# A change to a kernel

A Trainium2 kernel in raw Bass. Each change is traced through the code before it is run; then its result is given, and at the end why.

## The inputs

From the reference program:

~~~python
kernel_name = 'mk_xattn_ffn_d2_seqx_r4_3a98b7'
~~~

The reference program's inputs, by name, type and shape:

~~~text
x: float32 [4, 512, 512]
ctx_2048: float32 [4, 512, 512]
mask_BxS2_bk0: bool [4, 512]
L0_ffn_gate_w: float32 [1408, 512]
L0_ffn_up_w: float32 [1408, 512]
L0_ffn_down_w: float32 [512, 1408]
L0_ffn_gate_s: float32 [1408]
L0_ffn_up_s: float32 [1408]
L0_ffn_down_s: float32 [512]
L1_ffn_w_gate: float32 [2048, 512]
L1_ffn_w_up: float32 [2048, 512]
L1_ffn_w_down: float32 [512, 2048]
~~~

## The kernel

This version passes the check below. Parts that the changes do not touch are left out, as marked.

~~~python
import concourse.bass as bass
from concourse import mybir
from contextlib import ExitStack
T, D, B, S2 = 2048, 512, 4, 512
I0, I1 = 1408, 2048
P = 128
NT = T // P
TPB = NT // B
KD = D // P
C0, C1 = I0 // P, I1 // P
FP8_MAX, ACT_FLOOR, W_FLOOR = 448.0, 1e-4, 1e-6
Q_EPS, LN_EPS = 1e-5, 1e-5
ROUND_INT = 1.5 * 2.0 ** 23
ROUND_E4M3 = 1.5 * 2.0 ** 20
E4M3_LEAST = 2.0 ** -6
EXPONENT = 0x7F800000
MASKED = -1e30
ISQ_D, ISQ_I1 = float(D) ** -0.5, float(I1) ** -0.5
SM_SCALE = float(D) ** -0.5
def fused_blocks(nc, x, ctx_t, ctx_n, mask, gate_t, up_t, down_t, gate_s, up_s, down_s,
                 wg_t, wu_t, wd_t, had512, had128, eye, half, out):
    fp32, bf16, fp16 = mybir.dt.float32, mybir.dt.bfloat16, mybir.dt.float16
    i32, u8 = mybir.dt.int32, mybir.dt.uint8
    ALU = mybir.AluOpType
    ACT = mybir.ActivationFunctionType
    AX = mybir.AxisListType
    RMAX, RADD = bass.bass_isa.ReduceOp.max, bass.bass_isa.ReduceOp.add
    with ExitStack() as ctx:
        def sb(name, shape, dt=fp32):
            return ctx.enter_context(nc.sbuf_tensor(name, shape, dt))
        def sem(name):
            return ctx.enter_context(nc.semaphore(name))
        X = sb("X", [P, NT, D])
# ... lines 34 to 50 left out
        valid = sb("valid", [P, B])
        wabs = sb("wabs", [P, 3, NT])
        wsum = sb("wsum", [P, 3])
        wtot = sb("wtot", [P, 3])
# ... lines 55 to 62 left out
        KB = 256
        arena = sb("arena", [P, 161 * KB])
        def cut(kb, words, dt=fp32):
            a = arena[:, int(kb * KB):int(kb * KB) + words]
            return a if dt == fp32 else a.bitcast(dt)
# ... lines 68 to 84 left out
        hl = cut(93, 2816, fp16).rearrange("p (c m) -> p c m", c=C0)
        xhT = cut(104, 1024, fp16).rearrange("p (k m) -> p k m", k=KD)
        xlT = cut(108, 1024, fp16).rearrange("p (k m) -> p k m", k=KD)
        b_xn = [cut(112 + 2 * t, 512) for t in range(4)]
        b_sil = [cut(120 + 2 * u, 512) for u in range(2)]
        b_h = [cut(124 + 2 * u, 512) for u in range(2)]
# ... lines 91 to 102 left out
        HA = [cut(82 + 8 * u, 2048) for u in range(2)]
        HB = cut(98, 2048)
        HC = [cut(106 + 8 * u, 2048) for u in range(2)]
        hT = cut(122, 2048).rearrange("p (c m) -> p c m", c=C1)
        Y = cut(130, 2048)
# ... lines 108 to 121 left out
        ps = ctx.enter_context(nc.psum_tensor("ps", [P, 8, 512], fp32))
        def bank(i):
            return ps[:, i, :]
        def bank4(i):
            return ps[:, i, :].rearrange("p (k m) -> p k m", k=4)
        x_in = [sem(f"x_in{e}") for e in range(B)]
        cT_in, const_in, row_in, had_in = [sem(f"cT_in{e}") for e in range(B)], sem("const_in"), sem("row_in"), sem("had_in")
        w0_in, c_round, c_pround = sem("w0_in"), sem("c_round"), sem("c_pool_round")
        w1a_in = [sem("w1a_in0"), sem("w1a_in1")]
        w1a_done = sem("w1a_done")
# ... lines 132 to 137 left out
        for g in "abcd":
            st_step[g], st_rstd[g] = sem(g + "_stat"), sem(g + "_rstd")
        a_xn_r, a_smalls, a_v_r, a_round, a_xdq_r, a_tp, a_xT_r, a_mm, a_add = (
            sem("a_" + n) for n in ("xn_ready", "smalls", "v_ready", "rounding", "xdq_ready", "transposed", "xT_ready", "product", "added"))
        b_xn_r, b_tp, b_xh_r, b_xl_r, b_gu, b_sil_r, b_h_r, b_hh_r, b_hl_r, b_dn, b_scaled, b_add = (
            sem("b_" + n) for n in ("xn_ready", "transposed", "xh_ready", "xl_ready", "gate_up", "silu", "hidden", "hid_hi", "hid_lo", "down", "scaled", "added"))
        ctx2_in = sem("ctx2_in")
        c_xn_r, c_tp, c_xT_r, c_sc, c_neg, c_p_r, c_ptp, c_pT_r, c_ro, c_norm, c_add = (
            sem("c_" + n) for n in ("xn_ready", "transposed", "xT_ready", "scores", "neg_max", "probs", "probs_transposed", "pT_ready", "readout", "norm", "added"))
        d_xn_r, d_tp, d_xh_r, d_xl_r, d_f, d_fsm, d_fr, d_q_r, d_qtp, d_qT_r, d_gu, d_sil_r, d_h_r = (
            sem("d_" + n) for n in ("xn_ready", "transposed", "xh_ready", "xl_ready", "fwht", "front_smalls", "front_rounded", "q_ready", "q_transposed", "qT_ready", "gate_up", "silu", "hidden"))
# ... lines 149 to 154 left out
        def tile_of(t, j):
            return t[:, bass.ds(j, 1), :].rearrange("p a d -> p (a d)")
        def wait(eng, s, v):
            if not isinstance(v, int) or v > 0:
                eng.wait_ge(s, v)
        def tiles(eng, body, lead, lag):
            first = lag + 2 + lag % 2
            end = NT - lead - (NT - lead) % 2
            for k in range(-lead, first):
                body(k, k % 2)
            with eng.Fori(first // 2, end // 2) as pair:
                for u in range(2):
                    body(2 * pair + u, u)
            for k in range(end, NT + lag):
                body(k, k % 2)
        def blocks(t, e):
            return t[:, e, :, :].rearrange("p k (n m) -> p (k n) m", m=P)
        def flat(t, e):
            return t[:, e, :, :].rearrange("p k m -> p (k m)")
        def spread(t, e):
            return t[:, e, :].unsqueeze(2).to_broadcast([P, 16, P])
        def on(j):
            return not isinstance(j, int) or 0 <= j < NT
        block = ctx.enter_context(nc.Block())
        w1_src = [w.rearrange("(k p) i -> p k i", p=P) for w in (wg_t, wu_t)] + [wd_t.rearrange("(c p) n -> p c n", p=P)]
        def w1_chunk(n):
            if n < 8:
                return w1_src[n // 4][:, n % 4, :]
            return w1_src[2][:, 4 * (n - 8):4 * (n - 8) + 4, :]
        @block.sync
        def _(sp):
            for e in range(B):
                sp.dma_start(ctxT[:, e, :, :], ctx_t[e].rearrange("(k p) m -> p k m", p=P)).then_inc(cT_in[e], 16)
                sp.dma_start(X[:, TPB * e:TPB * e + TPB, :], x_v[:, TPB * e:TPB * e + TPB, :]).then_inc(x_in[e], 16)
                if e == 0:
                    for dst, src in ((I32[:, :], eye), (mhalf[:, :], half)):
# ... lines 191 to 193 left out
            for dst, src in ((gs[:, :], gate_s), (us[:, :], up_s), (ds_row[:, :], down_s), (cut(156, 512).bitcast(i32)[0:1, :], mask)):
                sp.dma_start(dst, src).then_inc(row_in, 16)
            def w1a_load(k):
                if k >= 2:
                    sp.wait_ge(w1a_done, 3 * (k - 1))
                for i in range(2):
                    sp.dma_start(w1a[k % 2][:, i, :], w1_src[i][:, k // 4, D * (k % 4):D * (k % 4) + D]).then_inc(w1a_in[k % 2], 16)
                sp.dma_start(w1a[k % 2][:, 2, :], w1_src[2][:, k, :]).then_inc(w1a_in[k % 2], 16)
            for k in range(NT):
                w1a_load(k)
            sp.wait_ge(a_add, NT)
            sp.wait_ge(bc_sb, 2)
            for n in range(12):
                if n >= 2:
                    sp.wait_ge(w1_done, n - 1)
                elif n == 0:
                    sp.wait_ge(w1a_done, 3 * NT)
                sp.dma_start(w1raw[n % 2], w1_chunk(n)).then_inc(w1_in[n % 2], 16)
            sp.wait_ge(w1_done, 12)
            for e in range(B):
                if e == 1:
                    sp.wait_ge(b_add, NT)
                if e:
                    sp.wait_ge(ctx2_in, 32 * e)
                for t, src in enumerate((ctx_t, ctx_n)):
                    sp.dma_start(ctxs[:, B - 1 - e, t, :, :], src[e].rearrange("(k p) m -> p k m", p=P)).then_inc(ctx2_in, 16)
            for j in range(0, NT, TPB):
                sp.wait_ge(d_add, j + TPB)
                sp.dma_start(out_v[:, j:j + TPB, :], X[:, j:j + TPB, :]).then_inc(out_done, 16)
            sp.wait_ge(out_done, 16 * B)
        @block.gpsimd
        def _(pool):
            def root(g, j, u):
                pool.wait_ge(st_step[g], 4 * j + 4)
                nc.gpsimd.tensor_tensor(rstd[:, u, :], ve[:, u, :], mhalf[:, :], ALU.pow).then_inc(st_rstd[g], 1)
            def maxima(e):
                pool.wait_ge(c_amax, e + 1)
                nc.gpsimd.partition_all_reduce(cmxa[:, e, :], cmx[:, e, :], P, RMAX).then_inc(c_all, 1)
            def context_rounding(e, step):
                n = 3 * (e - 1)
                if step == 0:
                    pool.wait_ge(wdq_r, e)
                    pool.wait_ge(c_step, 7 * e + 7)
                    nc.gpsimd.tensor_tensor(flat(wdq, e), flat(wdq, e), flat(ctxT, e), ALU.add).then_inc(c_pround, 1)
                elif step == 1:
                    pool.wait_ge(c_pround, 2 * e - 1)
                    nc.gpsimd.tensor_tensor(flat(wdq, e), flat(wdq, e), flat(ctxT, e), ALU.subtract).then_inc(c_pround, 1)
                else:
                    pool.wait_ge(c_pround, 2 * e)
                    nc.gpsimd.tensor_tensor(blocks(wdq, e), blocks(wdq, e), spread(csd, e), ALU.mult).then_inc(wdq_r, 1)
            pool.wait_ge(const_in, 32)
            maxima(0)
            for j in range(NT):
                if 3 <= j < B + 2:
                    maxima(j - 2)
                root("a", j, j % 2)
                if j == 3:
                    for dst, src in ((gW, gate_t.rearrange("(k p) i -> p k i", p=P)), (uW, up_t.rearrange("(k p) i -> p k i", p=P)),
                                     (dW, down_t.rearrange("(c p) n -> p c n", p=P))):
                        pool.dma_start(dst, src).then_inc(w0_in, 16)
                if 3 <= j < 12:
                    context_rounding((j - 3) // 3 + 1, (j - 3) % 3)
            pool.wait_ge(prep, 1)
            nc.gpsimd.partition_all_reduce(wtot[:, :], wsum[:, :], P, RADD).then_inc(prep, 1)
            tiles(pool, lambda k, u: on(k) and root("b", k, u), 0, 0)
            tiles(pool, lambda k, u: on(k) and root("c", k, u), 0, 0)
            def butterfly(j, u, s):
                src, dst = (HA[u], HB, HA[u], HB)[s], (HB, HA[u], HB, HC[u])[s]
                if s == 0:
                    pool.wait_ge(d_h_r, 4 * j + 4)
                wait(pool, d_bf, 4 * j + s)
                wait(pool, d_bfs, 4 * j + s)
                if s == 3:
                    wait(pool, d_htp, 4 * j - 4)
                a, b = (t.rearrange("p (a t w) -> p a t w", t=2, w=P << s) for t in (src, dst))
                nc.gpsimd.tensor_tensor(b[:, :, 1, :], a[:, :, 0, :], a[:, :, 1, :], ALU.subtract).then_inc(d_bfs, 1)
            def d_body(k, u):
                if on(k - 1):
                    butterfly(k - 1, 1 - u, 0)
                if on(k + 2):
                    root("d", k + 2, u)
                if on(k - 1):
                    for s in range(1, 4):
                        butterfly(k - 1, 1 - u, s)
            tiles(pool, d_body, 2, 1)
        def bf_bank(i):
            return ps[:, i, :].bitcast(bf16).rearrange("p (c m) -> p c m", c=8)
        qT_bank = ps[:, 4, 0:256].bitcast(bf16).rearrange("p (k m) -> p k m", k=KD)
        def used(c, n):
            return n - 1 if c >= 2 else (n, n - 2)[c]
        @block.scalar
        def _(act):
            def a_body(k, u):
                if on(k + 1):
                    w = 1 - u
                    act.wait_ge(a_smalls, 5 * (k + 1) + 5)
                    wait(act, a_round, 4 * k)
                    for b in range(KD):
                        nc.scalar.activation(a_v[w][:, b * P:b * P + P], a_xn[w][:, b * P:b * P + P], ACT.Copy,
                                             scale=a_sm[:, w, 3, b:b + 1]).then_inc(a_v_r, 1)
                if on(k):
                    act.wait_ge(a_round, 4 * k + 4)
                    wait(act, a_tp, k - 1)
                    for b in range(KD):
                        nc.scalar.activation(a_xdq[u][:, b * P:b * P + P], a_q[u][:, b * P:b * P + P], ACT.Copy,
                                             scale=a_sm[:, u, 4, b:b + 1]).then_inc(a_xdq_r, 1)
                    act.wait_ge(a_tp, k + 1)
                    wait(act, a_mm, k - 1)
                    nc.scalar.activation(a_xT[u], bank4(u), ACT.Copy).then_inc(a_xT_r, 1)
                    act.wait_ge(w1a_in[u], 48 * (k // 2) + 48 if isinstance(k, int) else 24 * (k - u) + 48)
                    for i in range(3):
                        nc.scalar.activation(w1a[u][:, i, :], w1a[u][:, i, :], ACT.Abs,
                                             accum_out=wabs[:, i, bass.ds(k, 1)]).then_inc(w1a_done, 1)
            tiles(act, a_body, 1, 0)
            def b_evac(g, t):
                act.wait_ge(b_tp, 4 * g + t + 1)
                if t == 0:
                    wait(act, b_gu, C0 * g)
                nc.scalar.activation(xhT[:, :, t * P:t * P + P], bank4(4 + t % 2), ACT.Copy).then_inc(b_xh_r, 1)
            def b_high(g, c):
                act.wait_ge(b_h_r, C0 * g + c + 1)
                if c == 0:
                    wait(act, b_dn, 4 * g)
                nc.scalar.activation(hh[:, c, :], b_h[c % 2], ACT.Copy).then_inc(b_hh_r, 1)
            def b_group(g, last):
                for c in range(C0):
                    n = C0 * g + c
                    act.wait_ge(b_gu, n + 1)
                    wait(act, b_h_r, used(c, n))
                    nc.scalar.activation(b_sil[c % 2], bank(2 * (c % 2)), ACT.Silu, scale=gs[:, c:c + 1]).then_inc(b_sil_r, 1)
                    if c >= 1:
                        b_high(g, c - 1)
                b_high(g, C0 - 1)
                if not last:
                    for t in range(4):
                        b_evac(g + 1, t)
            act.wait_ge(a_add, NT)
            act.wait_ge(row_in, 64)
            for t in range(4):
                b_evac(0, t)
            b_group(0, False)
            with act.Fori(1, 3) as g:
                b_group(g, False)
            b_group(3, True)
            def c_body(k, u):
                w = 1 - u
                if on(k + 1):
                    act.wait_ge(c_tp, k + 2)
                    wait(act, c_sc, k)
                    nc.scalar.activation(c_xT[w], bank4(w), ACT.Copy).then_inc(c_xT_r, 1)
                if on(k - 1):
                    act.wait_ge(c_ptp, k)
                    wait(act, c_ro, k - 2)
                    nc.scalar.activation(c_pT[w], bank4(4 + w), ACT.Copy).then_inc(c_pT_r, 1)
                if on(k):
                    act.wait_ge(c_neg, 2 * k + 2)
                    wait(act, c_ptp, k - 1)
                    wait(act, c_norm, 2 * k - 2)
                    nc.scalar.activation(c_p[u], bank(2 + u), ACT.Exp, bias=c_sm[:, u, 1:2], scale=SM_SCALE,
                                         accum_out=c_sm[:, u, 2:3]).then_inc(c_p_r, 1)
            act.wait_ge(b_add, NT)
            act.wait_ge(w1_done, 12)
            tiles(act, c_body, 1, 1)
            def d_silu(k, u, n):
                i = 4 * k + n
                act.wait_ge(d_gu, i + 1)
                wait(act, d_h_r, i - 1)
                nc.scalar.activation(d_sil[n % 2], bank(2 * (n % 2)), ACT.Silu, scale=f_sm[:, u, 4:5]).then_inc(d_sil_r, 1)
            def d_body(k, u):
                w = 1 - u
                front, mid, back, out_part = on(k + 1), on(k), on(k - 2), on(k - 3)
                if front:
                    act.wait_ge(d_tp, k + 2)
                    wait(act, d_f, k + 1)
                    nc.scalar.activation(d_xh, bank4(4), ACT.Copy).then_inc(d_xh_r, 1)
                if mid:
                    d_silu(k, u, 0)
                if out_part:
                    for n in range(2):
                        act.wait_ge(d_yqtp, 2 * (k - 3) + n + 1)
                        if n == 0:
# ... lines 375 to 378 left out
                if back:
                    for n in range(4):
                        act.wait_ge(d_htp, 4 * (k - 2) + n + 1)
                        if n == 0:
                            wait(act, d_y, 4 * (k - 2))
                        nc.scalar.activation(hT[:, 4 * n:4 * n + 4, :], bank4(6 + n % 2), ACT.Copy).then_inc(d_hT_r, 1)
                if mid:
                    d_silu(k, u, 2)
# ... lines 387 to 402 left out
                if back:
# ... lines 404 to 406 left out
                    for i in range(2):
                        nc.scalar.activation(yr[:, 1024 * i:1024 * i + 1024], Y[:, 1024 * i:1024 * i + 1024], ACT.Copy,
                                             bias=ROUND_INT, scale=y_sm[:, u, 7:8]).then_inc(d_yr, 1)
            act.wait_ge(c_add, NT)
            tiles(act, d_body, 1, 3)
        @block.vector
        def _(dve):
            V = nc.vector
            def stats(g, j, u):
                s = st_step[g]
                wait(dve, s, 4 * j - 4)
                wait(dve, st_rstd[g], j - 1)
                V.bn_stats(bn[:, u, :], tile_of(X, j)).then_inc(s, 1)
                dve.wait_ge(s, 4 * j + 1)
                V.memset(carrier[:, u:u + 1], 0.0).then_inc(s, 1)
                V.bn_aggr(mv[:, u, :], bn[:, u, :]).then_inc(s, 1)
                dve.wait_ge(s, 4 * j + 3)
                V.tensor_scalar(ve[:, u, :], mv[:, u, 1:2], LN_EPS, None, ALU.add).then_inc(s, 1)
            def norm(g, j, u, dst, ready):
                dve.wait_ge(st_rstd[g], j + 1)
                V.tensor_scalar(dst, tile_of(X, j), mv[:, u, 0:1], rstd[:, u, :], ALU.subtract, ALU.mult).then_inc(ready, 1)
            dve.wait_ge(const_in, 32)
            V.tensor_copy(I16[:, :], I32[:, :]).then_inc(eye16, 1)
            def context_scales(e):
                n = 7 * e
                dve.wait_ge(cT_in[e], 16)
                V.tensor_reduce(cmx[:, e, :], blocks(ctxT, e), AX.X, ALU.max, apply_absolute_value=True).then_inc(c_amax, 1)
                dve.wait_ge(c_all, e + 1)
                V.tensor_scalar(csafe[:, e, :], cmxa[:, e, :], W_FLOOR, None, ALU.max).then_inc(c_step, 1)
                dve.wait_ge(c_step, n + 1)
                V.reciprocal(cinv[:, e, :], csafe[:, e, :]).then_inc(c_step, 1)
                V.tensor_scalar(csd[:, e, :], csafe[:, e, :], 1.0 / FP8_MAX, None, ALU.mult).then_inc(c_step, 1)
                dve.wait_ge(c_step, n + 3)
                V.tensor_scalar(cinv[:, e, :], cinv[:, e, :], FP8_MAX, None, ALU.mult).then_inc(c_step, 1)
            def context_grid(e):
                n = 7 * e + 4
                dve.wait_ge(c_step, n)
                V.tensor_tensor(blocks(wdq, e), blocks(ctxT, e), spread(cinv, e), ALU.mult).then_inc(c_step, 1)
                dve.wait_ge(c_step, n + 1)
                grid = flat(ctxT, e)
                V.tensor_scalar(grid.bitcast(i32), flat(wdq, e).bitcast(i32), EXPONENT, None, ALU.bitwise_and).then_inc(c_step, 1)
                dve.wait_ge(c_step, n + 2)
                V.tensor_scalar(grid, grid, E4M3_LEAST, ROUND_E4M3, ALU.max, ALU.mult).then_inc(c_step, 1)
# ... lines 450 to 453 left out
            dve.wait_ge(c_round, 1)
            V.tensor_tensor(flat(wdq, 0), flat(wdq, 0), flat(ctxT, 0), ALU.subtract).then_inc(c_round, 1)
            dve.wait_ge(c_round, 2)
            V.tensor_tensor(blocks(wdq, 0), blocks(wdq, 0), spread(csd, 0), ALU.mult).then_inc(wdq_r, 1)
# ... lines 458 to 463 left out
                dve.wait_ge(a_smalls, n + 1)
                V.tensor_scalar(safe, a, ACT_FLOOR, None, ALU.max).then_inc(a_smalls, 1)
                dve.wait_ge(a_smalls, n + 2)
                V.reciprocal(inv, safe).then_inc(a_smalls, 1)
                V.tensor_scalar(back, safe, 1.0 / FP8_MAX, None, ALU.mult).then_inc(a_smalls, 1)
                dve.wait_ge(a_smalls, n + 4)
                V.tensor_scalar(to8, inv, FP8_MAX, None, ALU.mult).then_inc(a_smalls, 1)
            def a_rounding(j, u):
                n = 4 * j
                dve.wait_ge(a_v_r, 4 * j + 4)
                wait(dve, a_round, n)
                V.tensor_scalar(a_pow.bitcast(i32), a_v[u].bitcast(i32), EXPONENT, None, ALU.bitwise_and).then_inc(a_round, 1)
                dve.wait_ge(a_round, n + 1)
                V.tensor_scalar(a_grid, a_pow, E4M3_LEAST, ROUND_E4M3, ALU.max, ALU.mult).then_inc(a_round, 1)
                dve.wait_ge(a_round, n + 2)
                V.tensor_tensor(a_t, a_v[u], a_grid, ALU.add).then_inc(a_round, 1)
                dve.wait_ge(a_round, n + 3)
                wait(dve, a_xdq_r, 4 * j - 4)
                V.tensor_tensor(a_q[u], a_t, a_grid, ALU.subtract).then_inc(a_round, 1)
            def a_body(k, u):
                w = 1 - u
                if isinstance(k, int) and 1 <= k < B:
                    context_scales(k)
                    context_grid(k)
                if isinstance(k, int) and 1 < k <= B:
                    dve.wait_ge(x_in[k - 1], 16)
                if on(k + 2):
                    stats("a", k + 2, u)
                if on(k):
                    a_rounding(k, u)
                if on(k + 1):
                    wait(dve, a_v_r, 4 * k)
                    wait(dve, a_xdq_r, 4 * k)
                    norm("a", k + 1, w, a_xn[w], a_xn_r)
                    a_scales(k + 1, w)
                if on(k - 2):
                    dve.wait_ge(a_mm, k - 1)
                    V.tensor_tensor(tile_of(X, k - 2), tile_of(X, k - 2), bank(2 + u), ALU.add).then_inc(a_add, 1)
            dve.wait_ge(x_in[0], 16)
            tiles(dve, a_body, 2, 2)
            V.memset(one_f[:, :], 1.0).then_inc(prep0, 1)
            V.memset(one_bf[:, :], 1.0).then_inc(prep0, 1)
            dve.wait_ge(row_in, 64)
            V.tensor_reduce(vrow[:, :], mrow[:, :].rearrange("p (e m) -> p e m", e=B), AX.X, ALU.max).then_inc(prep0, 1)
            V.tensor_scalar(mbias[:, :], mrow[:, :], 1.0, -MASKED, ALU.subtract, ALU.mult).then_inc(prep0, 1)
            dve.wait_ge(bc_ps, 1)
            V.tensor_copy(ds_bc[:, :], bank(7)).then_inc(bc_sb, 1)
            V.tensor_copy(valid[:, :], bank(6)[:, 0:B]).then_inc(bc_sb, 1)
            dve.wait_ge(w1a_done, 3 * NT)
            V.tensor_reduce(wsum[:, :], wabs[:, :, :], AX.X, ALU.add).then_inc(prep, 1)
            dve.wait_ge(prep, 2)
            V.tensor_scalar(wscale[:, :], wtot[:, :], 1.0 / (D * I1), Q_EPS, ALU.mult, ALU.max).then_inc(prep, 1)
            dve.wait_ge(prep, 3)
            V.tensor_scalar(thr[:, :], wscale[:, :], 0.5, None, ALU.mult).then_inc(prep, 1)
            V.tensor_scalar(nthr[:, :], wscale[:, :], -0.5, None, ALU.mult).then_inc(prep, 1)
            def b_stats(g, t):
                stats("b", 4 * g + t, t % 2)
            def b_norm(g, t):
                wait(dve, b_tp, 4 * g + t - 3)
                norm("b", 4 * g + t, t % 2, b_xn[t], b_xn_r)
            def b_low(g, t):
                j = 4 * g + t
                dve.wait_ge(b_xh_r, j + 1)
                V.tensor_tensor(xlT[:, :, t * P:t * P + P], bank4(4 + t % 2), xhT[:, :, t * P:t * P + P],
                                ALU.subtract).then_inc(b_xl_r, 1)
            def h_low(g, c):
                dve.wait_ge(b_hh_r, C0 * g + c + 1)
                if c == 0:
                    wait(dve, b_dn, 4 * g)
                V.tensor_tensor(hl[:, c, :], b_h[c % 2], hh[:, c, :], ALU.subtract).then_inc(b_hl_r, 1)
            def round_weights(n, u, i):
                dve.wait_ge(w1_in[u], (n - u) * 8 + 16)
                wait(dve, w1_done, n - 1)
                V.tensor_scalar(b_mark[u], w1raw[u], nthr[:, bass.ds(i, 1)], None, ALU.is_lt).then_inc(w1_mark, 1)
                dve.wait_ge(w1_mark, n + 1)
                V.scalar_tensor_tensor(W1[:, bass.ds(n, 1), :].rearrange("p a w -> p (a w)"), w1raw[u], thr[:, bass.ds(i, 1)],
                                       b_mark[u], ALU.is_gt, ALU.subtract).then_inc(w1_done, 1)
            def b_group(g, last):
                for c in range(C0):
                    n = C0 * g + c
                    dve.wait_ge(b_sil_r, n + 1)
                    wait(dve, b_hl_r, used(c, n))
                    V.scalar_tensor_tensor(b_h[c % 2], bank(2 * (c % 2) + 1), us[:, c:c + 1], b_sil[c % 2],
                                           ALU.mult, ALU.mult).then_inc(b_h_r, 1)
                    if c >= 1:
                        h_low(g, c - 1)
                    if not last:
                        if c in (1, 3, 5, 7):
                            b_stats(g + 1, c // 2)
                        if c in (2, 4, 6, 8):
                            b_norm(g + 1, c // 2 - 1)
                            round_weights(4 * g + c // 2 - 1, (c // 2 - 1) % 2, g)
                h_low(g, C0 - 1)
                if not last:
                    for t in range(4):
                        b_low(g + 1, t)
                for t in range(4):
                    j = 4 * g + t
                    dve.wait_ge(b_dn, j + 1)
                    wait(dve, b_add, j - 1)
                    V.tensor_tensor(b_tmp[t % 2], bank(6 + t % 2), ds_bc[:, :], ALU.mult).then_inc(b_scaled, 1)
                    dve.wait_ge(b_scaled, j + 1)
                    V.tensor_tensor(tile_of(X, j), tile_of(X, j), b_tmp[t % 2], ALU.add).then_inc(b_add, 1)
            dve.wait_ge(a_add, NT)
            dve.wait_ge(bc_sb, 2)
            dve.wait_ge(prep, 5)
            for t in range(4):
                b_stats(0, t)
                b_norm(0, t)
            for t in range(4):
                b_low(0, t)
            b_group(0, False)
            with dve.Fori(1, 3) as g:
                b_group(g, False)
            b_group(3, True)
            def c_body(k, u):
                w = 1 - u
                if on(k + 2):
                    stats("c", k + 2, u)
                if on(k - 1):
                    dve.wait_ge(c_p_r, k)
                    wait(dve, c_add, k - 2)
                    V.reciprocal(c_sm[:, w, 3:4], c_sm[:, w, 2:3]).then_inc(c_norm, 1)
                    e = (k - 1) // 4
                    dve.wait_ge(c_norm, 2 * k - 1)
                    V.tensor_tensor(c_sm[:, w, 4:5], c_sm[:, w, 3:4], valid[:, bass.ds(e, 1)], ALU.mult).then_inc(c_norm, 1)
                if on(k + 2):
                    wait(dve, c_tp, k + 1)
                    norm("c", k + 2, u, c_xn[u], c_xn_r)
                if on(k):
                    dve.wait_ge(c_sc, k + 1)
                    wait(dve, c_p_r, k - 1)
                    V.tensor_reduce(c_sm[:, u, 0:1], bank(2 + u), AX.X, ALU.max, negate=True).then_inc(c_neg, 1)
                    dve.wait_ge(c_neg, 2 * k + 1)
                    V.tensor_scalar(c_sm[:, u, 1:2], c_sm[:, u, 0:1], SM_SCALE, None, ALU.mult).then_inc(c_neg, 1)
                if on(k - 1):
                    dve.wait_ge(c_norm, 2 * k)
                    dve.wait_ge(c_ro, k)
                    V.scalar_tensor_tensor(tile_of(X, k - 1), bank(6 + w), c_sm[:, w, 4:5], tile_of(X, k - 1),
                                           ALU.mult, ALU.add).then_inc(c_add, 1)
            dve.wait_ge(b_add, NT)
            dve.wait_ge(w1_done, 12)
            tiles(dve, c_body, 2, 1)
            def d_hidden(k, u, n):
                i = 4 * k + n
                dve.wait_ge(d_sil_r, i + 1)
                if n == 0:
                    wait(dve, d_bf, 4 * k - 4)
                    wait(dve, d_bfs, 4 * k - 4)
                V.scalar_tensor_tensor(HA[u][:, D * n:D * n + D], bank(2 * (n % 2) + 1), f_sm[:, u, 5:6], d_sil[n % 2],
                                       ALU.mult, ALU.mult).then_inc(d_h_r, 1)
            def butterfly(j, u, s):
                src, dst = (HA[u], HB, HA[u], HB)[s], (HB, HA[u], HB, HC[u])[s]
                if s == 0:
                    dve.wait_ge(d_h_r, 4 * j + 4)
                wait(dve, d_bf, 4 * j + s)
                wait(dve, d_bfs, 4 * j + s)
                if s == 3:
                    wait(dve, d_htp, 4 * j - 4)
                a, b = (t.rearrange("p (a t w) -> p a t w", t=2, w=P << s) for t in (src, dst))
                V.tensor_tensor(b[:, :, 0, :], a[:, :, 0, :], a[:, :, 1, :], ALU.add).then_inc(d_bf, 1)
# ... lines 625 to 655 left out
            def d_body(k, u):
                w = 1 - u
                front, mid, bfly, back, out_part = on(k + 1), on(k), on(k - 1), on(k - 2), on(k - 3)
                if out_part:
                    j = k - 3
                    for i in range(2):
                        part = slice(1024 * i, 1024 * i + 1024)
                        dve.wait_ge(d_yr, 2 * j + i + 1)
                        wait(dve, d_yqtp, 2 * j)
                        V.tensor_scalar(yq[:, part], yr[:, part], ROUND_INT, None, ALU.subtract).then_inc(d_yq_r, 1)
                if front:
                    dve.wait_ge(d_xh_r, k + 2)
                    V.tensor_tensor(d_xl, bank4(4), d_xh, ALU.subtract).then_inc(d_xl_r, 1)
                if mid:
                    d_hidden(k, u, 0)
                if bfly:
                    butterfly(k - 1, w, 0)
                if on(k + 2):
                    stats("d", k + 2, u)
                if mid:
                    d_hidden(k, u, 1)
                if bfly:
                    butterfly(k - 1, w, 1)
                if out_part:
                    dve.wait_ge(d_dn, j + 1)
                    V.scalar_tensor_tensor(tile_of(X, j), bank(5), y_sm[:, w, 8:9], tile_of(X, j),
                                           ALU.mult, ALU.add).then_inc(d_add, 1)
                if on(k + 2):
                    wait(dve, d_tp, k + 1)
                    norm("d", k + 2, u, d_xn[u], d_xn_r)
                if front:
                    front_scales(k + 1, w)
# ... lines 688 to 691 left out
                if front:
                    dve.wait_ge(d_fr, k + 2)
                    wait(dve, d_qtp, k + 1)
                    V.tensor_scalar(d_q, d_r, ROUND_INT, None, ALU.subtract).then_inc(d_q_r, 1)
                if back:
                    back_scales(k - 2, u)
                if mid:
                    d_hidden(k, u, 3)
                if bfly:
                    butterfly(k - 1, w, 3)
            dve.wait_ge(c_add, NT)
            tiles(dve, d_body, 2, 3)
        @block.tensor
        def _(pe):
            M = nc.tensor.matmul
            def transposes(dst, src, eye_sb, done):
                for b in range(KD):
                    last = nc.tensor.transpose(dst[:, b, :], src[:, b * P:b * P + P], eye_sb)
                last.then_inc(done, 1)
            def a_body(k, u):
                pe.wait_ge(a_xdq_r, 4 * k + 4)
                wait(pe, a_xT_r, k - 1)
                transposes(bank4(u), a_xdq[u], I32[:, :], a_tp)
                pe.wait_ge(a_xT_r, k + 1)
                wait(pe, a_add, k - 1)
                pe.wait_ge(wdq_r, k // 4 + 1)
                for b in range(KD):
                    last = M(bank(2 + u), a_xT[u][:, b, :],
                             wdq[:, bass.ds(k // 4, 1), b, :].rearrange("p a m -> p (a m)"), start=(b == 0), stop=(b == KD - 1))
                last.then_inc(a_mm, 1)
            pe.wait_ge(const_in, 32)
            tiles(pe, a_body, 0, 0)
            def b_transpose(g, t):
                j = 4 * g + t
                pe.wait_ge(b_xn_r, j + 1)
                wait(pe, b_xl_r, j - 1)
                transposes(bank4(4 + t % 2), b_xn[t], I32[:, :], b_tp)
            def b_group(g, last_group):
                pe.wait_ge(b_xl_r, 4 * g + 4)
                for c in range(C0):
                    wait(pe, b_h_r, used(c, C0 * g + c))
                    for i, W in enumerate((gW, uW)):
                        for b in range(KD):
                            for part in (xhT, xlT):
                                last = M(bank(2 * (c % 2) + i), W[:, b, c * P:c * P + P], part[:, b, :],
                                         start=(b == 0 and part is xhT), stop=(b == KD - 1 and part is xlT))
                    last.then_inc(b_gu, 1)
                if not last_group:
                    for t in range(4):
                        b_transpose(g + 1, t)
                for t in range(4):
                    wait(pe, b_scaled, 4 * g + t - 1)
                    for c in range(C0):
                        if t == 0:
                            pe.wait_ge(b_hl_r, C0 * g + c + 1)
                        for part in (hh, hl):
                            last = M(bank(6 + t % 2), part[:, c, t * P:t * P + P], dW[:, c, :],
                                     start=(c == 0 and part is hh), stop=(c == C0 - 1 and part is hl))
                    last.then_inc(b_dn, 1)
            pe.wait_ge(prep0, 4)
            pe.wait_ge(row_in, 64)
            M(bank(7), one_f[:, :], ds_row[:, :], start=True, stop=True)
            M(bank(6)[:, 0:B], one_f[:, :], vrow[:, :], start=True, stop=True).then_inc(bc_ps, 1)
            pe.wait_ge(a_add, NT)
            pe.wait_ge(w0_in, 48)
            pe.wait_ge(bc_sb, 2)
            for t in range(4):
                b_transpose(0, t)
            b_group(0, False)
            with pe.Fori(1, 3) as g:
                b_group(g, False)
            b_group(3, True)
            def c_body(k, u):
                w = 1 - u
                if on(k + 1):
                    pe.wait_ge(c_xn_r, k + 2)
                    wait(pe, c_xT_r, k)
                    transposes(bank4(w), c_xn[w], I32[:, :], c_tp)
                if on(k - 1):
                    pe.wait_ge(c_p_r, k)
                    wait(pe, c_pT_r, k - 2)
                    transposes(bank4(4 + w), c_p[w], I32[:, :], c_ptp)
                if on(k):
                    e = k // 4
                    pe.wait_ge(ctx2_in, 32 * e + 32)
                    pe.wait_ge(c_xT_r, k + 1)
                    wait(pe, c_p_r, k - 1)
                    M(bank(2 + u), one_bf[:, :], mbias[:, bass.ds(S2 * e, S2)], start=True, stop=False)
                    for b in range(KD):
                        last = M(bank(2 + u), c_xT[u][:, b, :],
                                 ctxs[:, bass.ds(B - 1 - e, 1), 0, b, :].rearrange("p a m -> p (a m)"), start=False, stop=(b == KD - 1))
                    last.then_inc(c_sc, 1)
                if on(k - 1):
                    e = (k - 1) // 4
                    pe.wait_ge(c_pT_r, k)
                    wait(pe, c_add, k - 2)
                    for b in range(KD):
                        last = M(bank(6 + w), c_pT[w][:, b, :],
                                 ctxs[:, bass.ds(B - 1 - e, 1), 1, b, :].rearrange("p a m -> p (a m)"), start=(b == 0), stop=(b == KD - 1))
                    last.then_inc(c_ro, 1)
            pe.wait_ge(b_add, NT)
            tiles(pe, c_body, 1, 1)
            def gate_up(k, u, n):
                if n == 0:
                    pe.wait_ge(d_qT_r, k + 1)
                wait(pe, d_h_r, 4 * k + n - 1)
                for i, W in enumerate((Wg, Wu)):
                    for b in range(KD):
                        last = M(bank(2 * (n % 2) + i), d_qT[u][:, b, :], W[:, b, D * n:D * n + D],
                                 start=(b == 0), stop=(b == KD - 1))
                last.then_inc(d_gu, 1)
            def d_body(k, u):
                w = 1 - u
                front, mid, back, out_part = on(k + 1), on(k), on(k - 2), on(k - 3)
                if front:
                    pe.wait_ge(d_xn_r, k + 2)
                    wait(pe, d_qT_r, k + 1)
                    transposes(bank4(4), d_xn[w], I32[:, :], d_tp)
                if mid:
                    gate_up(k, u, 0)
                if out_part:
                    wait(pe, d_Y_r, 4 * (k - 3) + 4)
                    for n in range(2):
                        pe.wait_ge(d_yq_r, 2 * (k - 3) + n + 1)
                        for b in range(8):
                            last = nc.tensor.transpose(bf_bank(6 + n)[:, b, :], yq[:, (8 * n + b) * P:(8 * n + b + 1) * P], I16[:, :])
                        last.then_inc(d_yqtp, 1)
                if mid:
                    gate_up(k, u, 1)
                if out_part:
                    for c in range(C1):
                        if c % 8 == 0:
                            pe.wait_ge(d_yqT_r, 2 * (k - 3) + c // 8 + 1)
                        last = M(bank(5), yqT[:, c, :], Wd[:, c, :], start=(c == 0), stop=(c == C1 - 1))
                    last.then_inc(d_dn, 1)
                if back:
                    j = k - 2
# ... lines 829 to 831 left out
                    for n in range(4):
                        if n >= 2:
                            pe.wait_ge(d_hT_r, 4 * j + n - 1)
                        transposes(bank4(6 + n % 2), HC[u][:, D * n:D * n + D], I32[:, :], d_htp)
                if front:
                    pe.wait_ge(d_xl_r, k + 2)
                    wait(pe, d_add, k - 2)
                    for b in range(KD):
                        for part in (d_xh, d_xl):
                            last = M(bank(5), part[:, b, :], H512[:, b, :],
                                     start=(b == 0 and part is d_xh), stop=(b == KD - 1 and part is d_xl))
                    last.then_inc(d_f, 1)
                if mid:
                    gate_up(k, u, 2)
                if back:
                    for n in range(4):
# ... lines 848 to 850 left out
                        for b in range(4):
                            last = M(bank(6 + n % 2)[:, b * P:b * P + P], hT[:, 4 * n + b, :], H128[:, :], start=True, stop=True)
                        last.then_inc(d_y, 1)
                if front:
                    pe.wait_ge(d_q_r, k + 2)
# ... lines 856 to 859 left out
            pe.wait_ge(eye16, 1)
            pe.wait_ge(c_add, NT)
            tiles(pe, d_body, 1, 3)
def kernel(x, ctx_2048, mask_BxS2_bk0, L0_ffn_gate_w, L0_ffn_up_w, L0_ffn_down_w, L0_ffn_gate_s, L0_ffn_up_s,
           L0_ffn_down_s, L1_ffn_w_gate, L1_ffn_w_up, L1_ffn_w_down):
    import numpy as np
    import concourse.bacc as bacc
    from concourse.bass_utils import run_bass_kernel_spmd
    h = np.ones((1, 1), np.float32)
# ... lines 869 to 890 left out
    args = [nc.dram_tensor(f"in_{n}", a.shape, mybir.dt.from_np(a.dtype), kind="ExternalInput").ap() for n, a in arrays.items()]
    out = nc.dram_tensor("out_x", (T, D), mybir.dt.float32, kind="ExternalOutput").ap()
# ... lines 893 to 896 left out
~~~

## The check

Each version is built for the chip and then run in the instruction-level simulator with its race detector on. The run must end, and the outputs must be finite and agree with the reference within bounds. A version can fail by a data race, a semaphore race, a deadlock, NaN or inf, wrong values, a read of memory that it has not written, or a refusal by the build. The simulator fills memory that was never written with NaN and refuses most reads of bytes that still belong to an earlier tile.

## Change 1, to the kernel above

~~~diff
--- before.py
+++ after.py
@@ -253,9 +253,13 @@
                         pool.dma_start(dst, src).then_inc(w0_in, 16)
                 if 3 <= j < 12:
                     context_rounding((j - 3) // 3 + 1, (j - 3) % 3)
+            for j in range(TPB):
+                root("b", j, j % 2)
             pool.wait_ge(prep, 1)
             nc.gpsimd.partition_all_reduce(wtot[:, :], wsum[:, :], P, RADD).then_inc(prep, 1)
-            tiles(pool, lambda k, u: on(k) and root("b", k, u), 0, 0)
+            with pool.Fori(TPB // 2, NT // 2) as pair:
+                for u in range(2):
+                    root("b", 2 * pair + u, u)
             tiles(pool, lambda k, u: on(k) and root("c", k, u), 0, 0)
             def butterfly(j, u, s):
                 src, dst = (HA[u], HB, HA[u], HB)[s], (HB, HA[u], HB, HC[u])[s]
@@ -328,9 +332,9 @@
                     for t in range(4):
                         b_evac(g + 1, t)
             act.wait_ge(a_add, NT)
-            act.wait_ge(row_in, 64)
             for t in range(4):
                 b_evac(0, t)
+            act.wait_ge(row_in, 64)
             b_group(0, False)
             with act.Fori(1, 3) as g:
                 b_group(g, False)
@@ -501,6 +505,24 @@
                     V.tensor_tensor(tile_of(X, k - 2), tile_of(X, k - 2), bank(2 + u), ALU.add).then_inc(a_add, 1)
             dve.wait_ge(x_in[0], 16)
             tiles(dve, a_body, 2, 2)
+            def b_stats(g, t):
+                stats("b", 4 * g + t, t % 2)
+            def b_norm(g, t):
+                wait(dve, b_tp, 4 * g + t - 3)
+                norm("b", 4 * g + t, t % 2, b_xn[t], b_xn_r)
+            def b_low(g, t):
+                j = 4 * g + t
+                dve.wait_ge(b_xh_r, j + 1)
+                V.tensor_tensor(xlT[:, :, t * P:t * P + P], bank4(4 + t % 2), xhT[:, :, t * P:t * P + P],
+                                ALU.subtract).then_inc(b_xl_r, 1)
+            dve.wait_ge(a_add, NT)
+            b_stats(0, 0)
+            for t in range(4):
+                if t < 3:
+                    b_stats(0, t + 1)
+                b_norm(0, t)
+            for t in range(4):
+                b_low(0, t)
             V.memset(one_f[:, :], 1.0).then_inc(prep0, 1)
             V.memset(one_bf[:, :], 1.0).then_inc(prep0, 1)
             dve.wait_ge(row_in, 64)
@@ -516,16 +538,6 @@
             dve.wait_ge(prep, 3)
             V.tensor_scalar(thr[:, :], wscale[:, :], 0.5, None, ALU.mult).then_inc(prep, 1)
             V.tensor_scalar(nthr[:, :], wscale[:, :], -0.5, None, ALU.mult).then_inc(prep, 1)
-            def b_stats(g, t):
-                stats("b", 4 * g + t, t % 2)
-            def b_norm(g, t):
-                wait(dve, b_tp, 4 * g + t - 3)
-                norm("b", 4 * g + t, t % 2, b_xn[t], b_xn_r)
-            def b_low(g, t):
-                j = 4 * g + t
-                dve.wait_ge(b_xh_r, j + 1)
-                V.tensor_tensor(xlT[:, :, t * P:t * P + P], bank4(4 + t % 2), xhT[:, :, t * P:t * P + P],
-                                ALU.subtract).then_inc(b_xl_r, 1)
             def h_low(g, c):
                 dve.wait_ge(b_hh_r, C0 * g + c + 1)
                 if c == 0:
@@ -555,23 +567,19 @@
                             round_weights(4 * g + c // 2 - 1, (c // 2 - 1) % 2, g)
                 h_low(g, C0 - 1)
                 if not last:
-                    for t in range(4):
-                        b_low(g + 1, t)
+                    b_low(g + 1, 0)
+                    b_low(g + 1, 1)
                 for t in range(4):
+                    if t in (1, 2) and not last:
+                        b_low(g + 1, t + 1)
                     j = 4 * g + t
                     dve.wait_ge(b_dn, j + 1)
                     wait(dve, b_add, j - 1)
                     V.tensor_tensor(b_tmp[t % 2], bank(6 + t % 2), ds_bc[:, :], ALU.mult).then_inc(b_scaled, 1)
                     dve.wait_ge(b_scaled, j + 1)
                     V.tensor_tensor(tile_of(X, j), tile_of(X, j), b_tmp[t % 2], ALU.add).then_inc(b_add, 1)
-            dve.wait_ge(a_add, NT)
             dve.wait_ge(bc_sb, 2)
             dve.wait_ge(prep, 5)
-            for t in range(4):
-                b_stats(0, t)
-                b_norm(0, t)
-            for t in range(4):
-                b_low(0, t)
             b_group(0, False)
             with dve.Fori(1, 3) as g:
                 b_group(g, False)
@@ -737,9 +745,11 @@
                                          start=(b == 0 and part is xhT), stop=(b == KD - 1 and part is xlT))
                     last.then_inc(b_gu, 1)
                 if not last_group:
-                    for t in range(4):
-                        b_transpose(g + 1, t)
+                    b_transpose(g + 1, 0)
+                    b_transpose(g + 1, 1)
                 for t in range(4):
+                    if t in (1, 2) and not last_group:
+                        b_transpose(g + 1, t + 1)
                     wait(pe, b_scaled, 4 * g + t - 1)
                     for c in range(C0):
                         if t == 0:
@@ -748,15 +758,15 @@
                             last = M(bank(6 + t % 2), part[:, c, t * P:t * P + P], dW[:, c, :],
                                      start=(c == 0 and part is hh), stop=(c == C0 - 1 and part is hl))
                     last.then_inc(b_dn, 1)
+            pe.wait_ge(a_add, NT)
+            pe.wait_ge(w0_in, 48)
+            for t in range(4):
+                b_transpose(0, t)
             pe.wait_ge(prep0, 4)
             pe.wait_ge(row_in, 64)
             M(bank(7), one_f[:, :], ds_row[:, :], start=True, stop=True)
             M(bank(6)[:, 0:B], one_f[:, :], vrow[:, :], start=True, stop=True).then_inc(bc_ps, 1)
-            pe.wait_ge(a_add, NT)
-            pe.wait_ge(w0_in, 48)
             pe.wait_ge(bc_sb, 2)
-            for t in range(4):
-                b_transpose(0, t)
             b_group(0, False)
             with pe.Fori(1, 3) as g:
                 b_group(g, False)
~~~

### Trace

**Step 1. Hunks.**
- Pool: `root("b", 0..3)` moves ahead of `pool.wait_ge(prep, 1)`. The rest becomes `Fori(TPB // 2, NT // 2)`. Touches `ve`, `rstd`, `b_stat`, `b_rstd`, `prep`.
- ACT: `row_in` 64 moves behind the four `b_evac(0, t)` (banks 4, 5, `xhT`).
- DVE: the group-0 prelude (stats, norms, `b_low`) moves ahead of the `prep0`, `bc_sb` and `prep` work, with stats one tile ahead. Touches `bn`, `mv`, `ve`, `b_xn`, `xlT`.
- DVE: the helper definitions leave their old place.
- DVE `b_group`: `b_low(g+1, 2)` and `b_low(g+1, 3)` move into the down loop at t = 1, 2. The old prelude and its `a_add` wait are removed.
- PE `b_group`: `b_transpose(g+1, 2)` and `b_transpose(g+1, 3)` move into the down loop at t = 1, 2.
- PE prelude: the `a_add` and `w0_in` waits and transposes come before the `prep0`/`row_in` matmuls into banks 6, 7.

**Step 2. Pool trip counts.** NT = 16, TPB = 4. `range(4)` gives j = 0..3, and `Fori(2, 8)` with two trips each gives 4..15. Every j occurs once, with u = j % 2, in order. The old form covered 0, 1, then 2..15: the same set. `root` waits `b_stat` >= 4j+4, a per-phase semaphore. The counts agree.

**Step 3. Can Pool and DVE block each other?** Pool now needs b_stat = 16 before it reaches `prep`. DVE reaches the four stats after only `a_add` 16 and earlier roots; the `prep` increments come later. The prelude does not wait on `prep`, so Pool's four roots finish, then DVE raises `prep` to 1, Pool to 2, and DVE goes on to 5. For tile 4, Pool waits b_stat 20, raised by `b_stats(1, 0)` inside group 0, after `prep` 5. There is no cycle.

**Step 4. Do stats one tile ahead break the two-slot ring?** DVE order: s0, s1, n0, s2, n1, s3, n2, n3.
- s1: b_stat >= 0 and b_rstd >= 0, both skipped; it uses slot 1.
- s2: b_stat >= 4, b_rstd >= 1; slot 0. Root 0 has read `ve[:, 0]` by then. n0, the reader of `mv[:, 0]` and `rstd[:, 0]`, is ahead in DVE's queue, which the Trainium skill gives as strict FIFO.
- s3: b_rstd >= 2; n1 is ahead of it.

Root 2 overwrites `rstd[:, 0]` after b_stat 12, whose last increment belongs to s2's final instruction. That instruction follows n0 and s2's own waits on completion. `norm` t waits b_rstd t+1. Within s1, the wait for 5 cannot be met without `bn_stats` of s1, as only four increments precede it; the wait for 7 likewise needs `bn_aggr`. Phase a's prologue issues stats in the same s0, s1, n0 order, but the closure is the waits above.

**Step 5. Group-0 handoff.** PE transposes 0, 1 need `b_xn_r` 1, 2 and write banks 4, 5. Transpose 2 waits `b_xl_r` 1, transpose 3 waits 2. DVE's `b_norm(0, 3)` waits `b_tp` 0, which is skipped, so DVE reaches `b_low(0, 0)`, which needs `b_xh_r` 1. ACT's `b_evac(0, 0)` needs `b_tp` 1 and b_gu 0. So 0 and 1 go round, then 2 and 3. PE also needs `w0_in` 48; Pool issued those DMAs at j = 3 of phase a. After this DVE raises `prep0` to 4, PE fills banks 7 and 6, and DVE raises `bc_sb` to 2. No wait runs backward.

**Step 6. Row scales.** Does ACT read `gs` too early? `b_evac` uses only bank 4/5 and `xhT`; the first `gs` read is in `b_group`, after `row_in` 64. DVE's `us` is read after its own retained `row_in` wait.

**Step 7. Group g down loop, g = 0.** PE: transposes 4, 5 (`b_xl_r` >= 3, 4, held); down 0; transpose 6 waits `b_xl_r` 5; down 1 waits `b_scaled` 0; transpose 7 waits 6; down 2 waits `b_scaled` 1; down 3 waits 2.
DVE: `h_low(10)`, `b_low` 4 and 5 (`b_xl_r` 5, 6), down 0 scaled and added, `b_low` 6, down 1, `b_low` 7, down 2, down 3.
`b_low` 6 needs `b_xh_r` 7, so `b_tp` 7, so PE transpose 6, which needs `b_xn_r` 7, `b_xl_r` 5 and PE's down 0. Down 0 needs `b_hl_r` 11, raised by `h_low(10)` ahead of everything in question. Down 2 needs `b_scaled` 1, before `b_low` 6 in DVE's queue; down 3 needs 2, which needs `b_dn` 2 after `b_low` 6. It all runs forward.
For g = 2 the numbers shift by 8 and the relation is unchanged; g = 3 skips the transposes and `b_low`.

**Step 8. Buffers in that loop.** Bank 4 is rewritten by transpose 6 only after `b_low` 4 has read it; bank 5 by transpose 7 after `b_low` 5. Down products sit in banks 6, 7, so no bank × quadrant is shared. `xhT` is overwritten only after `b_gu` C0·(g+1). Next gate/up waits `b_xl_r` 4g+8, which includes `b_low` 7. `b_xn[t]` for g+2 is written after `b_tp` 4(g+1)+t+1, so the later transposes are covered.

**Step 9. What did the early prelude lose?** `b_norm` and `b_low` used to follow `bc_sb` 2 and `prep` 5, hence `w1a_done` 48. Now DVE waits only `a_add` 16. ACT's last `Abs` on `w1a[1]` follows its `a_xT_r` increment and may still run then. Does `w1a` share bytes with `xhT` 104–108 KiB, `xlT` 108–112 or `b_xn` 112–120? The cut of `w1a` is left out. The printed `elif n == 0: sp.wait_ge(w1a_done, 3 * NT)` stands before the first `w1raw` load, but does not prove where `w1a` lies. `mrow` is at 156 KiB, clear of them. `one_f`, `vrow`, `ds_row` and `mbias` are also declared out of sight. All other phase-a tile readers, PE and ACT, precede `a_add` 16 through `a_mm` and `a_xT_r`.

**Step 10. Other readers of moved waits.** Sync's `bc_sb` 2 wait merely comes later. DVE still waits `bc_sb` and `prep` before `b_group`, so `ds_bc`, `thr` and `nthr` are written first. Phase a uses banks 0–3, so banks 4, 5 are free for the early transposes. Both bank 6/7 DVE reads precede the down products through PE's `bc_sb` wait.

**Step 11. Weighing.** No printed line shows a missing order, cycle or wrong count. The riskiest new access is the early write of `b_xn`, `xhT` and `xlT` while ACT finishes `w1a`; only the unprinted placement decides it. The riskiest printed one, transpose 6 into bank 4, is closed by `wait(pe, b_xl_r, j - 1)`. The forecast is a pass, with a data race on `w1a` as the remaining risk.

Verdict before the run: it passes the check (chance of passing: 77 in 100).

### Result

The version passed the check.

## Why change 1 passed

A near version deadlocked:

~~~text
DeadlockException: Deadlock detected!
simulate(): machine quiescent with 36 timeline(s) still parked — deadlock:
  core 0 I-132: parked on SemWait { wait: SyncWait { sync_type: semaphore, id: 126, ant_name: Some("bc_sb"), wait_mode: sem_ge_imm, wait_value: Some(2), wait_reg: None }, receive_overhead_ns: 0 }
  core 0 I-1996: parked on SemWait { wait: SyncWait { sync_type: semaphore, id: 133, ant_name: Some("b_rstd"), wait_mode: sem_ge_imm, wait_value: Some(1), wait_reg: None }, receive_overhead_ns: 7 }
[cut]
~~~

From that version to this one:

~~~diff
--- before.py
+++ after.py
@@ -254,7 +254,11 @@
                 if 3 <= j < 12:
                     context_rounding((j - 3) // 3 + 1, (j - 3) % 3)
+            for j in range(TPB):
+                root("b", j, j % 2)
             pool.wait_ge(prep, 1)
             nc.gpsimd.partition_all_reduce(wtot[:, :], wsum[:, :], P, RADD).then_inc(prep, 1)
-            tiles(pool, lambda k, u: on(k) and root("b", k, u), 0, 0)
+            with pool.Fori(TPB // 2, NT // 2) as pair:
+                for u in range(2):
+                    root("b", 2 * pair + u, u)
             tiles(pool, lambda k, u: on(k) and root("c", k, u), 0, 0)
             def butterfly(j, u, s):
@@ -513,6 +517,8 @@
                                 ALU.subtract).then_inc(b_xl_r, 1)
             dve.wait_ge(a_add, NT)
+            b_stats(0, 0)
             for t in range(4):
-                b_stats(0, t)
+                if t < 3:
+                    b_stats(0, t + 1)
                 b_norm(0, t)
             for t in range(4):
~~~

The order most easily broken is Pool against DVE. DVE now runs its group-0 norms first, and each waits `st_rstd[g]` at j + 1, which only Pool's `root("b", ...)` raises. DVE's first `prep` increment, on `wsum`, comes after that prelude.

The added `for j in range(TPB): root("b", j, j % 2)` stands before `pool.wait_ge(prep, 1)`, so `b_rstd` reaches 4 without `prep`. Root 4 needs `b_stat` 20, from `b_stats(1, 0)` inside group 0, when `prep` is already 5.

The near version kept every b root behind `pool.wait_ge(prep, 1)`. Its message shows a wait on `b_rstd` for 1: that value matches `norm` for tile 0. Pool would then be parked on `prep`, whose producer sits behind that norm; the message lines naming Pool are cut, so that half is read from the code. The `bc_sb` wait for 2 is downstream, since DVE raises it only after that prelude, ahead of its first `prep` increment.

The second hunk only changes how early stats run. Without the first hunk, tile 0's norm would have met the same closed loop in either stats order. The rule is from the code: an in-order instruction stream cannot pass a wait whose only producer is queued behind an instruction that needs work which that stream holds behind the wait.

The trace in hindsight. Step 3 decided it: Pool's four roots depend on stats that do not depend on `prep`, and `b_stat` 20 is reached only after `prep` 5. This rules out the very loop the near version ran into. Steps 5 and 7 close the PE, ACT and DVE handoffs with the right values. No step that decides the verdict is false. Step 7's shift by 8 for g = 2 holds for the tile counters only; the `b_hl_r` value 11 becomes 33. Step 11 names one tile too many: `xlT` waits for `b_xh_r`, so only the early writes of `b_xn` and `xhT` could meet `w1a`. Step 9 rests on left-out lines: the placement of `w1a` is not printed, and "`mrow` is at 156 KiB" is a guess from the mask's DMA destination. The simulator's race detector reported nothing there, which settles the `w1a` doubt for the checked run; nothing was run on a chip.

To carry over. When work on one engine is moved ahead of a semaphore increment, look at every other engine that supplies that work and check that it does not itself wait on that increment first.
